# A change to a kernel

A Trainium2 kernel in raw Bass for eight cores. Each change is traced through the code before it is run; then its result is given, and at the end why.

## The inputs

From the reference program:

~~~python
kernel_name = 'mk_metaformer_d1_conv_nhwc512_r4_8652d1'
~~~

The reference program's inputs, by name, type and shape, before any split over the cores:

~~~text
x: float32 [32, 56, 56, 128]
L0_conv_w1: float32 [1, 1, 128, 64]
L0_conv_g1: float32 [64]
L0_conv_b1: float32 [64]
L0_conv_m1: float32 [64]
L0_conv_v1: float32 [64]
L0_conv_w2: float32 [3, 3, 2, 64]
L0_conv_g2: float32 [64]
L0_conv_b2: float32 [64]
L0_conv_m2: float32 [64]
L0_conv_v2: float32 [64]
L0_conv_w3: float32 [1, 1, 64, 128]
L0_conv_g3: float32 [128]
L0_conv_b3: float32 [128]
L0_conv_m3: float32 [128]
L0_conv_v3: float32 [128]
L0_ffn_Wa: float32 [3, 40, 40]
L0_ffn_ba: float32 [3, 40]
L0_ffn_Ws: float32 [3, 40, 40]
L0_ffn_bs: float32 [3, 40]
~~~

## The kernel

This version passes the check below. Parts that the changes do not touch are left out, as marked.

~~~python
from contextlib import ExitStack
import numpy as np
import concourse.bass as bass
from concourse import mybir
F32 = mybir.dt.float32
BF16 = mybir.dt.bfloat16
ALU = mybir.AluOpType
ACT = mybir.ActivationFunctionType
AX_X = mybir.AxisListType.X
P = 128
CORES = 8
BATCH_ALL, HEIGHT, WIDTH, C = 32, 56, 56, 128
BATCH = BATCH_ALL // CORES
CM = 64
HALF = CM // 2
PAIRS = BATCH // 2
NJ, NQ = 7, 8
NPAIR = (NJ + 1) // 2
NK, NO = 4, 2
RING = HEIGHT // (NK * NO)
GROUPS = PAIRS * RING
NT = NJ * P
NH = NT // NO
WPAD = 2
WROW = NJ * NQ * 2
WSLOT = WPAD + WROW
WLEN = RING * NK * WSLOT + 2 * WPAD
WIN_ROWS = (1, 2, 0, 3)
GE = 40
UNITS = 3
U0 = GE + 1
U1 = GE + 2
FW = 32
FB = UNITS * FW
NB = 3
NOUT = 6
YROWS = 32
YSTEP = 11
NIBBLE = 16
BN_EPS = 0.001
LN1_EPS, LN2_EPS = 1e-6, 1e-5
ROUND = float(2 ** 23)
BIG = float(2 ** 100)
F_NIB, F_HI, F_MID, F_LO, F_ONE, F_OFF = 0, 9, 15, 19, 21, 24
BEHIND = 5
ACT_TILES = 3
BASE_TILES, LAST_TILES, LAST = 1, 5, 4
LAST_FREE = 3
WARM = 6
KEEP_WARM = 5
STEPS = GROUPS + 12
FILLED, DRAINS = 6, 14
N_VAR = 1
N_LN = N_VAR + 4
N_RS = 3
N_FEAT = 17
F_READ = 5
N_POST = 10
K_ID, K_W16, K_IOTA, K_EPS, K_NHALF, K_PART = 0, 128, 176, 192, 206, 207
K_END = K_PART + 3
E_BN = K_END
E_W1 = E_BN + 4 * 4
EARLY = E_W1 + CM
# ... lines 64 to 68 left out
LATE = L_L2 + (2 * NB - 1) * YROWS
def build(nc, x, early, late, out):
    ctx = ExitStack()
    with ctx:
        def sb(name, shape, dt=F32):
            return ctx.enter_context(nc.sbuf_tensor(name, shape, dt))
        def sem(name):
            return ctx.enter_context(nc.semaphore(name))
# ... lines 77 to 84 left out
        l1_sb = late_sb[0:UNITS * U0, L_L1:L_L2].rearrange("p (s n) -> p s n", s=2)
        l2_sb = late_sb[0:UNITS * U1, L_L2:LATE].rearrange("p (b n) -> p b n", n=YROWS)
        warm = sb("warm", [P, 1])
        bn_scale = sb("bn_scale", [P, 4])
# ... lines 89 to 108 left out
        o_sb = sb("o_sb", [P, RING, NJ, C])
        feat = sb("feat", [P, RING, NB * FB], BF16)
        picks = sb("picks", [P, RING, NJ, 2])
        stats = sb("stats", [P, RING, 2, 2 * NPAIR, 3])
# ... lines 113 to 128 left out
        notadd = sb("notadd", [P, NJ])
        ft_sb = sb("ft_sb", [FB, 2, NB * P], BF16)
        h0_sb = sb("h0_sb", [UNITS * U0, 3, 4 * P])
        h1_sb = sb("h1_sb", [UNITS * U1, 5 * P])
        yt_sb = sb("yt_sb", [NB * YROWS, P])
        both = sb("both", [P, NJ, 3, 2])
        ysel = sb("ysel", [P, NJ, 3])
        yclip = sb("yclip", [P, NJ, 3])
        active = sb("active", [P, NJ])
        yround = sb("yround", [P, NJ, 2])
        target = sb("target", [P, NJ, 2])
        hot = sb("hot", [P, NJ, 2, NIBBLE])
        pt = ctx.enter_context(nc.psum_tensor("pt", [P, 1024], F32))
        p3 = ctx.enter_context(nc.psum_tensor("p3", [P, 1024], F32))
        p1 = ctx.enter_context(nc.psum_tensor("p1", [P, 512], F32))
        p2 = ctx.enter_context(nc.psum_tensor("p2", [P, 512], F32))
        ph0 = ctx.enter_context(nc.psum_tensor("ph0", [P, 512], F32))
        pm = ctx.enter_context(nc.psum_tensor("pm", [P, 512], F32))
        ph1 = pm
        pyt = p1[0:NB * YROWS, 0:P]
        py = pt[:, NT:NT + NB * YROWS]
        early_loaded = sem("early_loaded")
        late_loaded = sem("late_loaded")
        warm_ready = sem("warm_ready")
        x_loaded = [sem(f"x_loaded{v}") for v in range(RING)]
        rows_copied = [sem(f"rows_copied{v}") for v in range(RING)]
        out_stored = [sem(f"out_stored{v}") for v in range(RING)]
        bn_folded = sem("bn_folded")
        bn3_psum = sem("bn3_psum")
        setup_steps = sem("setup_steps")
        rings_cleared = sem("rings_cleared")
        stats1_taken = sem("stats1_taken")
# ... lines 161 to 167 left out
        c1_psum = sem("c1_psum")
        win_ready = sem("win_ready")
        c2_psum = sem("c2_psum")
        h2_ready = sem("h2_ready")
        c3_psum = sem("c3_psum")
        yc_ready = sem("yc_ready")
        x1_psum = sem("x1_psum")
        x1_ready = sem("x1_ready")
        feat_steps = sem("feat_steps")
        ft_psum = sem("ft_psum")
# ... lines 178 to 182 left out
        yt_psum = sem("yt_psum")
        yt_ready = sem("yt_ready")
        y_psum = sem("y_psum")
        base_ready = sem("base_ready")
# ... lines 187 to 191 left out
        N_SETUP = CONV3_SETUP + 9 + UNITS + 2
        N_BN = 5
        N_CLEARED = 6
        BN_SCALE1, BN_SCALE2, BN_SCALE3 = 0, 2, 3
        def at(g, count, stage, *part):
            if 0 <= g < count:
                stage(g, *part)
        def base_tiles(g):
            return LAST_TILES if g >= GROUPS - LAST else BASE_TILES
        def feature_rows(g):
            return (p2 if g >= GROUPS - LAST_FREE else ph0)[0:FB, 0:NB * P // 2].bitcast(BF16)
        def layer0_bank(g, c):
            return p3[:, 512:1024] if c == 1 and g >= GROUPS - LAST_FREE else ph0
        with nc.Block() as block:
            @block.sync
            def _(sp):
                def load(g):
                    pair, v = divmod(g, RING)
                    if g >= RING:
                        sp.wait_ge(x1_ready, g - RING + 1)
                    sp.dma_start(x_sb[:, v].rearrange("p j c -> p (j c)"), x[g]).then_inc(x_loaded[v], 16)
                def copy_rows(g):
                    pair, v = divmod(g, RING)
                    sp.wait_ge(win_ready, 2 * g + 2)
                    k = NK * v
                    n = NK - 1 if v == RING - 1 else NK
                    sp.dma_start(win[CM:CM + HALF, :, WSLOT * (k + 1):WSLOT * (k + 1 + n)],
                                 win[HALF:CM, :, WSLOT * k:WSLOT * (k + n)]).then_inc(rows_copied[v], 16)
                    n = 1 if v == 0 else 0
                    sp.dma_start(win[CM + HALF:P, :, WSLOT * (k - 1 + n):WSLOT * (k + NK - 1)],
                                 win[0:HALF, :, WSLOT * (k + n):WSLOT * (k + NK)]).then_inc(rows_copied[v], 16)
                def store(g):
                    pair, v = divmod(g, RING)
                    sp.wait_ge(post_steps, N_POST * (g + 1))
                    sp.dma_start(out[g], o_sb[:, v].rearrange("p j c -> p (j c)")).then_inc(out_stored[v], 16)
                for step in range(STEPS):
                    if step < FILLED:
                        at(step, GROUPS, load)
                        at(step - 4, GROUPS, copy_rows)
                    elif step < DRAINS:
                        at(step, GROUPS, load)
                        at(step - 4, GROUPS, copy_rows)
                        at(step - 11, GROUPS, store)
                    else:
                        at(step - 4, GROUPS, copy_rows)
                        at(step - 11, GROUPS, store)
                for v in range(RING):
                    sp.wait_ge(out_stored[v], 16 * PAIRS)
            @block.tensor
            def _(pe):
                def warm_up(_):
                    for n in range(WARM):
                        nc.tensor.matmul(pm[:].rearrange("p (n c) -> p n c", c=P), ones[:], ones[:, None, :].to_broadcast([P, 4, P]),
                                         start=True, stop=True)
                def keep_warm(_):
                    nc.tensor.matmul(pm[:, 0:2 * P].rearrange("p (n c) -> p n c", c=P), ones[:], ones[:, None, :].to_broadcast([P, 2, P]),
                                     start=True, stop=True)
# ... lines 249 to 251 left out
                def spread_conv3(_):
                    pe.wait_ge(setup_steps, BN3_DIAG)
                    nc.tensor.matmul(p3[:, 0:C], ones[:], diag[:], start=True, stop=True).then_inc(bn3_psum, 1)
                def transpose(g):
                    v = g % RING
                    pe.wait_ge(z_ready, g + 1)
                    pe.wait_ge(z_act_ready, g + 1)
                    if g >= 1:
                        pe.wait_ge(zt_ready, g)
                    shown = g - 8
                    if shown >= 0:
                        pe.wait_ge(post_steps, N_POST * shown + 1)
                    for j in range(NJ):
                        last = nc.tensor.transpose(pt[:, P * j:P * j + P], z_sb[:, v, j], ident)
                    last.then_inc(zt_psum, 1)
                def conv1(g):
                    v = g % RING
                    pe.wait_ge(zt_ready, g + 1)
                    if g >= 1:
                        pe.wait_ge(win_ready, 2 * g)
                    shown = min(g - 7, GROUPS - 1)
                    if shown >= 0:
                        pe.wait_ge(yt_ready, shown + 1)
                    for h in range(2):
                        for o in range(NO):
                            b = NO * h + o
                            last = nc.tensor.matmul(p1[32 * b:32 * b + 32, 0:NH].rearrange("p (j a) -> p j a", j=NJ),
                                                    w1_sb[:, HALF * h:HALF * h + HALF], zt_sb[:, v, :, 64 * o:64 * o + 64],
                                                    start=True, stop=True)
                    last.then_inc(c1_psum, 1)
                def conv2(g, dx):
                    pair, v = divmod(g, RING)
                    if dx == 0:
                        if g == 0:
                            pe.wait_ge(late_loaded, 16)
                        pe.wait_ge(win_ready, 2 * g + 2)
                        if v == 0:
                            pe.wait_ge(rows_copied[v], 32 * (pair + 1))
# ... lines 290 to 297 left out
                            b = NO * o + h
                            last = nc.tensor.matmul(p2[32 * b:32 * b + 32, 0:NH].rearrange("p (k a) -> p k a", k=NK),
                                                    v2_sb[:, h, dx + 1, HALF * o:HALF * o + HALF], rows,
                                                    start=(dx == 0), stop=(dx == -1))
                    if dx == -1:
                        last.then_inc(c2_psum, 1)
                def conv3(g):
                    pe.wait_ge(h2_ready, g + 1)
                    if g == 0:
                        pe.wait_ge(setup_steps, CONV3_SETUP)
                    if g >= 1:
                        pe.wait_ge(x1_ready, g)
                    for o in range(NO):
                        rows = slice(CM * o, CM * o + CM)
                        last = nc.tensor.matmul(p3[:, 512 * o:512 * o + NH], w3_sb[rows], h2_sb[rows], start=True, stop=True)
                    last.then_inc(c3_psum, 1)
                def turn_back(g):
                    pe.wait_ge(yc_ready, g + 1)
                    for j in range(NJ):
                        last = nc.tensor.transpose(p3[:, P * j:P * j + P], yc_sb[:, j], ident)
                    last.then_inc(x1_psum, 1)
                def features(g):
                    v = g % RING
                    pe.wait_ge(feat_steps, N_FEAT * (g + 1))
                    if g == 0:
# ... lines 323 to 326 left out
                    elif g >= 1:
                        pe.wait_ge(h0_ready, 3 * g)
                    for b in range(NB):
                        last = nc.tensor.transpose(feature_rows(g)[:, P * b:P * b + P], feat[:, v, FB * b:FB * b + FB], ident_bf[:])
                    last.then_inc(ft_psum, 1)
                def cols(c):
                    return (0, 2 * P) if c < 2 else (2 * P, P)
                def layer0(g, c):
                    v = g % RING
                    if c == 0:
                        pe.wait_ge(ft_ready, g + 1)
                    if c > 0 and g >= GROUPS - LAST_FREE:
                        if c == 1:
                            pe.wait_ge(x1_ready, GROUPS)
                        else:
                            pe.wait_ge(h0_ready, 3 * g + 1)
# ... lines 343 to 348 left out
                    last.then_inc(h0_psum, 1)
                def layer1(g, c):
                    if c == 0 and g >= 1:
                        pe.wait_ge(h1_ready, 2 * g)
                    if c == 2:
                        pe.wait_ge(h1_ready, 2 * g + 1)
                    pe.wait_ge(h0_ready, 3 * g + c + 1)
                    lo, n = cols(c)
                    first = 2 * P if c == 1 else 0
                    for p in range(2):
                        last = nc.tensor.matmul(ph1[0:UNITS * U1, first:first + n], l1_sb[:, p], h0_sb[:, c, n * p:n * p + n],
                                                start=(p == 0), stop=(p == 1))
                    last.then_inc(h1_psum, 1)
                def layer2(g):
                    v = g % RING
                    pe.wait_ge(h1_ready, 2 * g + 2)
                    if g >= 1:
                        pe.wait_ge(yt_ready, g)
                    newest = min(g + 6, GROUPS - 1)
                    if newest >= 0:
                        pe.wait_ge(win_ready, 2 * (newest + 1))
                    for c, b in ((0, 0), (0, 1), (2, 2), (1, 0), (1, 1)):
                        w = l2_sb[:, 2 * b + (c if b < 2 else 0)]
                        last = nc.tensor.matmul(pyt[YROWS * b:YROWS * (b + 1)], w, h1_sb[:, 2 * P * c + P * (b % 2):2 * P * c + P * (b % 2) + P],
                                                start=(c != 1), stop=(c != 0), skip_group_check=True)
                    last.then_inc(yt_psum, 1)
                def outputs(g):
                    v = g % RING
                    pe.wait_ge(yt_ready, g + 1)
                    if g >= 1:
                        pe.wait_ge(post_steps, N_POST * (g - 1) + 1)
                    t = min(g + 7, GROUPS - 1)
                    if t >= 0:
                        pe.wait_ge(zt_ready, t + 1)
                    nc.tensor.transpose(py, yt_sb[:], ident[0:NB * YROWS, 0:NB * YROWS]).then_inc(y_psum, 1)
                for step in range(STEPS):
                    if step < FILLED:
                        at(step - 2, GROUPS, transpose)
                        at(step - 5, GROUPS, conv2, 0)
                        at(step - 5, GROUPS, conv2, 1)
                        at(step - 3, 1, spread_conv3)
                        at(step - 5, GROUPS, conv2, -1)
                        at(step - 2, KEEP_WARM, keep_warm)
                        at(step - 2, GROUPS, conv1)
                        at(step - 5, GROUPS, conv3)
                    elif step < DRAINS:
                        at(step - 5, GROUPS, conv2, 0)
                        at(step - 6, GROUPS, turn_back)
                        at(step - 8, GROUPS, features)
                        at(step - 9, GROUPS, layer1, 2)
                        at(step - 10, GROUPS, outputs)
                        at(step - 5, GROUPS, conv2, 1)
                        at(step - 8, GROUPS, layer0, 0)
                        at(step - 5, GROUPS, conv2, -1)
                        at(step - 2, GROUPS, transpose)
                        at(step - 8, GROUPS, layer1, 0)
                        at(step - 8, GROUPS, layer0, 1)
                        at(step - 9, GROUPS, layer2)
                        at(step - 2, KEEP_WARM, keep_warm)
                        at(step - 5, GROUPS, conv3)
                        at(step - 2, GROUPS, conv1)
                        at(step - 8, GROUPS, layer0, 2)
                        at(step - 8, GROUPS, layer1, 1)
                    else:
                        at(step - 8, GROUPS, features)
                        at(step - 5, GROUPS, conv2, 0)
                        at(step - 6, GROUPS, turn_back)
                        at(step - 10, GROUPS, outputs)
                        at(step - 9, GROUPS, layer1, 2)
                        at(step - 8, GROUPS, layer0, 0)
                        at(step - 5, GROUPS, conv2, 1)
                        at(step - 2, GROUPS, transpose)
                        at(step - 5, GROUPS, conv2, -1)
                        at(step - 8, GROUPS, layer0, 1)
                        at(step - 9, GROUPS, layer2)
                        at(step - 8, GROUPS, layer1, 0)
                        at(step - 5, GROUPS, conv3)
                        at(step - 2, GROUPS, conv1)
                        at(step - 8, GROUPS, layer0, 2)
                        at(step - 8, GROUPS, layer1, 1)
            @block.scalar
            def _(act):
                act.dma_start(early_sb[:], early).then_inc(early_loaded, 16)
                act.dma_start(late_sb[:], late).then_inc(late_loaded, 16)
                act.wait_ge(warm_ready, 1)
                nc.scalar.activation(warm[:], warm[:], ACT.Sqrt)
                def zt_out(g):
                    v = g % RING
                    act.wait_ge(zt_psum, g + 1)
                    if g >= RING:
                        act.wait_ge(c1_psum, g - RING + 1)
                        act.wait_ge(yc_ready, g - RING + 1)
                    nc.scalar.copy(zt_sb[:, v].rearrange("p j t -> p (j t)"), pt[:, 0:NT]).then_inc(zt_ready, 1)
                def win_out(g, h):
                    v = g % RING
                    if h == 0:
# ... lines 445 to 451 left out
                    dst = win[0:CM, h, WSLOT * NK * v:WSLOT * NK * (v + 1)].rearrange("p (k a) -> p k a", a=WSLOT)[:, :, WPAD:]
                    nc.scalar.activation(dst, p1[block, 0:NH].rearrange("p (a k) -> p k a", k=NK), ACT.Relu,
                                         scale=bn_scale[block, BN_SCALE1 + h:BN_SCALE1 + h + 1],
                                         bias=bn_bias[block, BN_SCALE1 + h:BN_SCALE1 + h + 1]).then_inc(win_ready, 1)
                def h2_out(g):
                    v = g % RING
                    act.wait_ge(c2_psum, g + 1)
                    if g >= 1:
                        act.wait_ge(c3_psum, g)
                    nc.scalar.activation(h2_sb[:].rearrange("p (j a k) -> p j a k", j=NJ, k=NK),
                                         p2[:, 0:NH].rearrange("p (k j a) -> p j a k", k=NK, j=NJ), ACT.Relu,
                                         scale=bn_scale[:, BN_SCALE2:BN_SCALE2 + 1],
                                         bias=bn_bias[:, BN_SCALE2:BN_SCALE2 + 1]).then_inc(h2_ready, 1)
                def normalise_act(g, part):
                    v = g % RING
                    if part == 0:
                        act.wait_ge(rs_steps, N_RS * (g + 1))
                        if g >= RING:
                            act.wait_ge(zt_psum, g - RING + 1)
                    for j in range(1) if part == 0 else range(1, ACT_TILES):
                        last = nc.scalar.activation(z_sb[:, v, j], x_sb[:, v, j], ACT.Identity,
                                                    scale=rs_sb[:, v, 0, j:j + 1], bias=rs_sb[:, v, 1, j:j + 1])
                    if part == 1:
                        last.then_inc(z_act_ready, 1)
                def base_act(g, part):
                    v = g % RING
                    w = (v + BEHIND) % RING
                    if part == 0:
                        act.wait_ge(rs_steps, N_RS * (g + BEHIND + 1))
                        act.wait_ge(feat_steps, N_FEAT * g + F_READ)
                    half = (base_tiles(g) + 1) // 2
                    for j in range(half) if part == 0 else range(half, base_tiles(g)):
                        nc.scalar.activation(o_sb[:, v, j], o_sb[:, v, j], ACT.Identity,
                                             scale=rs_sb[:, w, 2, NJ + j:NJ + j + 1],
                                             bias=rs_sb[:, w, 1, NJ + j:NJ + j + 1]).then_inc(base_act_ready, 1)
                def ft_out(g):
                    v = g % RING
                    act.wait_ge(ft_psum, g + 1)
                    if g >= 2:
                        act.wait_ge(h0_psum, 3 * (g - 1))
                    nc.scalar.copy(ft_sb[:, g % 2], feature_rows(g)).then_inc(ft_ready, 1)
                def h0_out(g, c):
                    v = g % RING
                    n = 4 * P if c < 2 else 2 * P
                    act.wait_ge(h0_psum, 3 * g + c + 1)
                    if g >= 1:
                        act.wait_ge(h1_psum, 3 * (g - 1) + c + 1)
                    nc.scalar.activation(h0_sb[:, c, 0:n], layer0_bank(g, c)[0:UNITS * U0, 0:n], ACT.Relu).then_inc(h0_ready, 1)
                def h1_out(g, part):
                    lo, n = ((0, 4 * P), (4 * P, P))[part]
                    act.wait_ge(h1_psum, 3 * g + 2 + part)
                    if g >= 1:
                        act.wait_ge(yt_psum, g)
                    nc.scalar.activation(h1_sb[:, lo:lo + n], ph1[0:UNITS * U1, 0:n], ACT.Relu).then_inc(h1_ready, 1)
                def yt_out(g):
                    v = g % RING
                    act.wait_ge(yt_psum, g + 1)
                    if g >= 1:
                        act.wait_ge(y_psum, g)
                    nc.scalar.copy(yt_sb[:], pyt).then_inc(yt_ready, 1)
                def roots(n):
                    w = n % RING
                    act.wait_ge(ln_steps, N_LN * n + N_VAR)
                    nc.scalar.activation(std[:], veps[:, w], ACT.Sqrt).then_inc(std_ready, 1)
                for step in range(STEPS):
                    if step < FILLED:
                        at(step - 2, GROUPS, normalise_act, 0)
                        at(step - 2, GROUPS, normalise_act, 1)
                        at(step - 1, GROUPS + BEHIND, roots)
                        at(step - 3, GROUPS, win_out, 0)
                        at(step - 3, GROUPS, win_out, 1)
                        at(step - 2, GROUPS, zt_out)
                        at(step - 5, GROUPS, h2_out)
                    elif step < DRAINS:
                        at(step - 2, GROUPS, normalise_act, 0)
                        at(step - 9, GROUPS, h1_out, 0)
                        at(step - 2, GROUPS, normalise_act, 1)
                        at(step - 8, GROUPS, ft_out)
                        at(step - 3, GROUPS, win_out, 0)
                        at(step - 9, GROUPS, h1_out, 1)
                        at(step - 3, GROUPS, win_out, 1)
                        at(step - 8, GROUPS, h0_out, 0)
                        at(step - 5, GROUPS, h2_out)
                        at(step - 8, GROUPS, base_act, 0)
                        at(step - 8, GROUPS, base_act, 1)
                        at(step - 2, GROUPS, zt_out)
                        at(step - 1, GROUPS + BEHIND, roots)
                        at(step - 9, GROUPS, yt_out)
                        at(step - 8, GROUPS, h0_out, 1)
                        at(step - 8, GROUPS, h0_out, 2)
                    else:
                        at(step - 3, GROUPS, win_out, 0)
                        at(step - 8, GROUPS, base_act, 0)
                        at(step - 8, GROUPS, base_act, 1)
                        at(step - 9, GROUPS, h1_out, 0)
                        at(step - 8, GROUPS, ft_out)
                        at(step - 2, GROUPS, normalise_act, 0)
                        at(step - 2, GROUPS, normalise_act, 1)
                        at(step - 9, GROUPS, h1_out, 1)
                        at(step - 8, GROUPS, h0_out, 0)
                        at(step - 3, GROUPS, win_out, 1)
                        at(step - 5, GROUPS, h2_out)
                        at(step - 2, GROUPS, zt_out)
                        at(step - 1, GROUPS + BEHIND, roots)
                        at(step - 8, GROUPS, h0_out, 1)
                        at(step - 9, GROUPS, yt_out)
                        at(step - 8, GROUPS, h0_out, 2)
            @block.gpsimd
            def _(pool):
                nc.gpsimd.memset(ones[:], 1.0).then_inc(rings_cleared, 1)
                pads = win[:, :, WSLOT:-WSLOT - 2 * WPAD].rearrange("p h (k a) -> p h k a", a=WSLOT)[:, :, :, 0:WPAD]
                nc.gpsimd.memset(pads, 0.0).then_inc(rings_cleared, 1)
                nc.gpsimd.memset(win[:, :, 0:WSLOT], 0.0).then_inc(rings_cleared, 1)
                nc.gpsimd.memset(win[:, :, -WSLOT - 2 * WPAD:], 0.0).then_inc(rings_cleared, 1)
                nc.gpsimd.memset(feat[:], 0.0).then_inc(rings_cleared, 1)
                nc.gpsimd.memset(l0_sb[:], 0.0).then_inc(rings_cleared, 1)
                pool.wait_ge(early_loaded, 16)
                gain, shift, mean, var = (bn_sb[:, n] for n in range(4))
                nc.gpsimd.tensor_scalar(bn_tmp[:], var, 1.0, BN_EPS, ALU.mult, ALU.add).then_inc(bn_folded, 1)
                pool.wait_ge(bn_folded, 1)
# ... lines 572 to 578 left out
                def scales(n):
                    w = n % RING
                    pool.wait_ge(ln_steps, N_LN * (n + 1))
                    nc.gpsimd.tensor_scalar(rs_sb[:, w, 3].rearrange("p (n j) -> p n j", n=2), stats[:, w, :, 0:NJ, 1], -1.0, 1.0,
                                            ALU.mult, ALU.mult).then_inc(rs_steps, 1)
                    nc.gpsimd.tensor_scalar(rs_sb[:, w, 2], rs_sb[:, w, 0], 1.0, 1.0, ALU.mult, ALU.add).then_inc(rs_steps, 1)
                    pool.wait_ge(rs_steps, N_RS * n + 1)
                    nc.gpsimd.tensor_tensor(rs_sb[:, w, 1], rs_sb[:, w, 0], rs_sb[:, w, 3], ALU.mult).then_inc(rs_steps, 1)
# ... lines 587 to 599 left out
                def normalise(g):
                    v = g % RING
                    pool.wait_ge(rs_steps, N_RS * (g + 1))
                    if g >= RING:
                        pool.wait_ge(zt_psum, g - RING + 1)
                    pool.nop(nofuse=True)
                    for j in range(ACT_TILES, NJ):
                        last = nc.gpsimd.tensor_scalar(z_sb[:, v, j], x_sb[:, v, j], rs_sb[:, v, 0, j:j + 1],
                                                       rs_sb[:, v, 1, j:j + 1], ALU.mult, ALU.add)
                    last.then_inc(z_ready, 1)
# ... lines 610 to 623 left out
            def _(dve):
# ... lines 625 to 628 left out
                def fold_conv3(_):
                    dve.wait_ge(bn_folded, N_BN)
                    nc.vector.tensor_scalar(diag[:], ident, bn_scale[:, BN_SCALE3:BN_SCALE3 + 1], None, ALU.mult).then_inc(setup_steps, 1)
                def split_conv3(_):
                    dve.wait_ge(late_loaded, 16)
                    dve.wait_ge(bn3_psum, 1)
                    nc.vector.tensor_tensor(w3_sb[:], w3_raw, p3[:, 0:C], ALU.mult).then_inc(setup_steps, 1)
                def split_layer0(_):
                    k = CONV3_SETUP
# ... lines 638 to 665 left out
                def pair_of(tiles, i):
                    if 2 * i + 1 < NJ:
                        return tiles[:, 2 * i:2 * i + 2].rearrange("p t c -> p c t")
                    return tiles[:, 2 * i, :, None].to_broadcast([P, C, 2])
                def stats1(g, i):
                    pair, v = divmod(g, RING)
                    if i == 0:
                        dve.wait_ge(x_loaded[v], 16 * (pair + 1))
                    last = nc.vector.bn_stats(stats[:, v, 0, 2 * i:2 * i + 2].rearrange("p t s -> p (t s)"), pair_of(x_sb[:, v], i))
                    if i == NPAIR - 1:
                        last.then_inc(stats1_taken, 1)
                def stats2(g, i):
                    v = g % RING
                    if i == 0:
                        dve.wait_ge(x1_ready, g + 1)
                    last = nc.vector.bn_stats(stats[:, (v + BEHIND) % RING, 1, 2 * i:2 * i + 2].rearrange("p t s -> p (t s)"),
                                              pair_of(o_sb[:, v], i))
                    if i == NPAIR - 1:
                        last.then_inc(stats2_taken, 1)
                def moments(n):
                    w = n % RING
                    dve.wait_ge(stats1_taken, min(n, GROUPS - 1) + 1)
                    if n >= BEHIND:
                        dve.wait_ge(stats2_taken, n - BEHIND + 1)
                    if n >= RING:
                        dve.wait_ge(z_ready, n - RING + 1)
                        dve.wait_ge(z_act_ready, n - RING + 1)
                    nc.vector.scalar_tensor_tensor(veps[:, w].rearrange("p (n j) -> p n j", n=2), stats[:, w, :, 0:NJ, 2], 1.0 / C,
                                                   eps.rearrange("p (n j) -> p n j", n=2), ALU.mult, ALU.add).then_inc(ln_steps, 1)
                def inverse(n, part):
                    w = n % RING
                    k = N_LN * n + N_VAR
# ... lines 698 to 713 left out
                def residual(g, part):
                    pair, v = divmod(g, RING)
                    if part == 0:
                        dve.wait_ge(c3_psum, g + 1)
                        for o in range(NO):
                            last = nc.vector.scalar_tensor_tensor(yc_sb[:, :, 64 * o:64 * o + 64],
                                                                  p3[:, 512 * o:512 * o + NH].rearrange("p (j a) -> p j a", j=NJ),
                                                                  bn_bias[:, BN_SCALE3:BN_SCALE3 + 1], zt_sb[:, v, :, 64 * o:64 * o + 64],
                                                                  ALU.add, ALU.add)
                        last.then_inc(yc_ready, 1)
                    else:
                        dve.wait_ge(x1_psum, g + 1)
                        if g >= RING:
                            dve.wait_ge(out_stored[v], 16 * pair)
                        nc.vector.scalar_tensor_tensor(o_sb[:, v].rearrange("p j c -> p (j c)"), p3[:, 0:NT], 0.0,
                                                       x_sb[:, v].rearrange("p j c -> p (j c)"),
                                                       ALU.max, ALU.add).then_inc(x1_ready, 1)
                def features(g, part):
                    v = g % RING
                    w = (v + BEHIND) % RING
# ... lines 734 to 736 left out
                    def spread(ap, n):
                        return ap[:, :, :, None].to_broadcast([P, NJ, ap.shape[2], n])
                    def each(ap, n):
                        return ap[:, :, None].to_broadcast([P, NJ, n])
# ... lines 741 to 769 left out
                    elif part == 4:
                        dve.wait_ge(feat_steps, k + 7)
                        nc.vector.tensor_reduce(best[:], hits[:].rearrange("p t (a n) -> p t a n", n=NIBBLE), AX_X, ALU.min).then_inc(feat_steps, 1)
                        dve.wait_ge(feat_steps, k + 8)
                        nc.vector.tensor_copy(f[:, :, F_MID:F_LO].rearrange("p t (a n) -> p t a n", n=2), spread(rest[:], 2)).then_inc(feat_steps, 1)
# ... lines 775 to 783 left out
                    else:
# ... lines 785 to 788 left out
                        nc.vector.tensor_scalar(f[:, :, F_OFF:F_OFF + 2], m, -1.0, 1.0, ALU.mult, ALU.add).then_inc(feat_steps, 1)
                def post(g, part):
                    v = g % RING
                    k = N_POST * g
# ... lines 793 to 801 left out
                    elif part == 2:
                        dve.wait_ge(post_steps, k + 3)
                        nc.vector.tensor_scalar(yclip[:], ysel[:], 0.0, float(NIBBLE - 1), ALU.max, ALU.min).then_inc(post_steps, 1)
                    elif part == 3:
                        dve.wait_ge(post_steps, k + 4)
# ... lines 807 to 827 left out
                for step in range(STEPS):
                    if step < FILLED:
                        at(step - 3, GROUPS + BEHIND, inverse, 0)
                        at(step - 3, GROUPS + BEHIND, inverse, 1)
                        at(step - 3, GROUPS + BEHIND, inverse, 2)
                        at(step - 3, GROUPS + BEHIND, inverse, 3)
                        at(step - 2, GROUPS, stats1, 1)
                        at(step - 2, GROUPS, stats1, 2)
                        at(step - 2, GROUPS, stats1, 3)
                        at(step - 4, 1, fold_conv3)
                        at(step - 2, GROUPS + BEHIND, moments)
                        at(step - 1, GROUPS, stats1, 0)
                    elif step < DRAINS:
                        at(step - 12, GROUPS, post, 5)
                        at(step - 7, 1, split_layer0)
                        at(step - 3, GROUPS + BEHIND, inverse, 0)
                        at(step - 12, GROUPS, post, 6)
                        at(step - 2, GROUPS, stats1, 1)
                        at(step - 3, GROUPS + BEHIND, inverse, 1)
                        at(step - 12, GROUPS, post, 7)
                        at(step - 3, GROUPS + BEHIND, inverse, 2)
                        at(step - 9, GROUPS, features, 3)
                        at(step - 3, GROUPS + BEHIND, inverse, 3)
                        at(step - 12, GROUPS, post, 8)
                        at(step - 6, 1, split_conv3)
                        at(step - 7, GROUPS, residual, 0)
                        at(step - 9, GROUPS, features, 4)
                        at(step - 9, GROUPS, features, 5)
                        at(step - 9, GROUPS, features, 6)
                        at(step - 2, GROUPS, stats1, 2)
                        at(step - 2, GROUPS, stats1, 3)
                        at(step - 7, GROUPS, residual, 1)
                        at(step - 11, GROUPS, post, 0)
                        at(step - 7, GROUPS, stats2, 0)
                        at(step - 11, GROUPS, post, 1)
                        at(step - 7, GROUPS, stats2, 1)
                        at(step - 11, GROUPS, post, 2)
                        at(step - 7, GROUPS, stats2, 2)
                        at(step - 11, GROUPS, post, 3)
                        at(step - 7, GROUPS, stats2, 3)
                        at(step - 11, GROUPS, post, 4)
                        at(step - 1, GROUPS, stats1, 0)
                        at(step - 2, GROUPS + BEHIND, moments)
                        at(step - 8, GROUPS, features, 0)
                        at(step - 8, GROUPS, features, 1)
                        at(step - 8, GROUPS, features, 2)
                    else:
                        at(step - 9, GROUPS, features, 3)
                        at(step - 3, GROUPS + BEHIND, inverse, 0)
                        at(step - 7, GROUPS, residual, 0)
                        at(step - 9, GROUPS, features, 4)
                        at(step - 3, GROUPS + BEHIND, inverse, 1)
                        at(step - 9, GROUPS, features, 5)
                        at(step - 3, GROUPS + BEHIND, inverse, 2)
                        at(step - 2, GROUPS, stats1, 1)
                        at(step - 9, GROUPS, features, 6)
                        at(step - 3, GROUPS + BEHIND, inverse, 3)
                        at(step - 12, GROUPS, post, 5)
                        at(step - 7, GROUPS, residual, 1)
                        at(step - 12, GROUPS, post, 6)
                        at(step - 12, GROUPS, post, 7)
                        at(step - 12, GROUPS, post, 8)
                        at(step - 11, GROUPS, post, 0)
                        at(step - 2, GROUPS, stats1, 2)
                        at(step - 7, GROUPS, stats2, 0)
                        at(step - 2, GROUPS, stats1, 3)
                        at(step - 1, GROUPS, stats1, 0)
                        at(step - 7, GROUPS, stats2, 1)
                        at(step - 11, GROUPS, post, 1)
                        at(step - 7, GROUPS, stats2, 2)
                        at(step - 11, GROUPS, post, 2)
                        at(step - 7, GROUPS, stats2, 3)
                        at(step - 11, GROUPS, post, 3)
                        at(step - 2, GROUPS + BEHIND, moments)
                        at(step - 11, GROUPS, post, 4)
                        at(step - 8, GROUPS, features, 0)
                        at(step - 8, GROUPS, features, 1)
                        at(step - 8, GROUPS, features, 2)
def _constants():
    k = np.zeros((P, K_END), np.float32)
    k[:, K_ID:K_ID + P] = np.eye(P)
    k[:, K_W16:K_W16 + 48] = np.tile(np.arange(-16, 0), 3)
    k[:, K_IOTA:K_IOTA + 16] = np.arange(1, 17)
    k[:, K_EPS:K_EPS + NJ] = LN1_EPS
    k[:, K_EPS + NJ:K_EPS + 2 * NJ] = LN2_EPS
    k[:, K_NHALF] = -0.5
    for row, part in _feature_parts():
        for t in range(UNITS):
            k[FW * t + row, K_PART + part] = 1.0
    return k
def _feature_parts():
    rows = [(F_NIB + 3 * a + n, n) for a in range(3) for n in range(3)]
    rows += [(F_HI + 3 * a + n, n) for a in range(2) for n in range(3)]
    rows += [(F_MID + 2 * a + n, n) for a in range(2) for n in range(2)]
    rows += [(F_LO + a, 0) for a in range(2)]
    rows += [(F_ONE + n, n) for n in range(3)]
    rows += [(F_OFF + a, 0) for a in range(2)]
    return rows
# ... lines 926 to 943 left out
def _place(inputs):
# ... lines 945 to 947 left out
    for n, part in enumerate("gbmv"):
        p1, p2, p3 = f[part + "1"], f[part + "2"], f[part + "3"]
        bn[:, n, 0] = np.tile(p1[:HALF], 4)
        bn[:, n, 1] = np.tile(p1[HALF:], 4)
        bn[:, n, 2] = np.tile(p2, 2)
        bn[:, n, 3] = p3
    v2 = np.zeros((4, HALF, 2, 3, NO, HALF), np.float32)
    for row in range(4):
# ... lines 956 to 961 left out
    l0 = np.tile(_layer0(W, bias).transpose(2, 0, 1, 3), (UNITS, 1, 1, 1))
    l1 = np.zeros((UNITS, U0, 2, UNITS, U1), np.float32)
    l2 = np.zeros((UNITS, U1, 2 * NB - 1, YROWS), np.float32)
    for p in range(2):
        for t in range(UNITS):
# ... lines 967 to 969 left out
        def head(t, m, row, which):
            l2[t, :GE, m, row] = W[p][2][which]
            l2[t, GE + p, m, row] = bias[p][2][which]
        last = GE - 1
        for j in range(NJ):
            b, t = divmod(j, UNITS)
            row = YSTEP * j - YROWS * b + p
            if b < NB - 1:
                head(t, 2 * b, row, 25)
                head(t, 2 * b + 1, row + 2, 25)
# ... lines 980 to 988 left out
    w3 = np.tile(f["w3"].reshape(CM, C), (NO, 1))
# ... lines 990 to 992 left out
IMAGE_DIMS = (PAIRS, 2, RING, NK, NO, NJ, NQ, C)
GROUP_ORDER = (0, 2, 4, 6, 1, 3, 5, 7)
def _to_groups(images):
    return np.ascontiguousarray(images.reshape(IMAGE_DIMS).transpose(GROUP_ORDER)).reshape(GROUPS, P, NT)
def _from_groups(groups):
    dims = [IMAGE_DIMS[d] for d in GROUP_ORDER]
    return groups.reshape(dims).transpose(np.argsort(GROUP_ORDER)).reshape(BATCH, HEIGHT, WIDTH, C)
def kernel(**inputs):
    import concourse.bacc as bacc
    from concourse.bass_utils import run_bass_kernel_spmd as run
    nc = bacc.Bacc("TRN2", target_bir_lowering=False, num_devices=CORES)
    weights = {f"{n}_dram": a for n, a in _place({n: a for n, a in inputs.items() if n != "x"}).items()}
    x = np.asarray(inputs["x"]).reshape(CORES, BATCH, HEIGHT, WIDTH, C)
    per_core = [{"x_dram": _to_groups(x[core]), **weights} for core in range(CORES)]
    args = [nc.dram_tensor(n, a.shape, mybir.dt.from_np(a.dtype), kind="ExternalInput").ap() for n, a in per_core[0].items()]
    args.append(nc.dram_tensor("out_dram", (GROUPS, P, NT), F32, kind="ExternalOutput").ap())
    build(nc, *args)
    results = run(nc, per_core, core_ids=list(range(CORES))).results
    return np.concatenate([_from_groups(r["out_dram"]) for r in results], axis=0)
~~~

## The check

Each version is built for the chip and then run in the instruction-level simulator with its race detector on. The run must end, and the outputs must be finite and agree with the reference within bounds. A version can fail by a data race, a semaphore race, a deadlock, NaN or inf, wrong values, a read of memory that it has not written, or a refusal by the build. The simulator fills memory that was never written with NaN and refuses most reads of bytes that still belong to an earlier tile.

## Change 1, to the kernel above

~~~diff
--- before.py
+++ after.py
@@ -391,39 +391,40 @@
                         at(step - 2, KEEP_WARM, keep_warm)
                         at(step - 2, GROUPS, conv1)
                         at(step - 5, GROUPS, conv3)
+                        at(step - 5, GROUPS, turn_back)
                     elif step < DRAINS:
+                        at(step - 8, GROUPS, features)
+                        at(step - 10, GROUPS, outputs)
+                        at(step - 9, GROUPS, layer1, 2)
+                        at(step - 2, GROUPS, transpose)
+                        at(step - 8, GROUPS, layer0, 0)
                         at(step - 5, GROUPS, conv2, 0)
-                        at(step - 6, GROUPS, turn_back)
-                        at(step - 8, GROUPS, features)
-                        at(step - 9, GROUPS, layer1, 2)
-                        at(step - 10, GROUPS, outputs)
                         at(step - 5, GROUPS, conv2, 1)
-                        at(step - 8, GROUPS, layer0, 0)
                         at(step - 5, GROUPS, conv2, -1)
-                        at(step - 2, GROUPS, transpose)
-                        at(step - 8, GROUPS, layer1, 0)
-                        at(step - 8, GROUPS, layer0, 1)
                         at(step - 9, GROUPS, layer2)
                         at(step - 2, KEEP_WARM, keep_warm)
+                        at(step - 2, GROUPS, conv1)
                         at(step - 5, GROUPS, conv3)
-                        at(step - 2, GROUPS, conv1)
+                        at(step - 8, GROUPS, layer0, 1)
+                        at(step - 8, GROUPS, layer1, 0)
+                        at(step - 5, GROUPS, turn_back)
                         at(step - 8, GROUPS, layer0, 2)
                         at(step - 8, GROUPS, layer1, 1)
                     else:
                         at(step - 8, GROUPS, features)
-                        at(step - 5, GROUPS, conv2, 0)
-                        at(step - 6, GROUPS, turn_back)
                         at(step - 10, GROUPS, outputs)
                         at(step - 9, GROUPS, layer1, 2)
+                        at(step - 2, GROUPS, transpose)
                         at(step - 8, GROUPS, layer0, 0)
+                        at(step - 5, GROUPS, conv2, 0)
                         at(step - 5, GROUPS, conv2, 1)
-                        at(step - 2, GROUPS, transpose)
                         at(step - 5, GROUPS, conv2, -1)
+                        at(step - 9, GROUPS, layer2)
+                        at(step - 2, GROUPS, conv1)
+                        at(step - 5, GROUPS, conv3)
                         at(step - 8, GROUPS, layer0, 1)
-                        at(step - 9, GROUPS, layer2)
                         at(step - 8, GROUPS, layer1, 0)
-                        at(step - 5, GROUPS, conv3)
-                        at(step - 2, GROUPS, conv1)
+                        at(step - 5, GROUPS, turn_back)
                         at(step - 8, GROUPS, layer0, 2)
                         at(step - 8, GROUPS, layer1, 1)
             @block.scalar
@@ -515,47 +516,47 @@
                     nc.scalar.activation(std[:], veps[:, w], ACT.Sqrt).then_inc(std_ready, 1)
                 for step in range(STEPS):
                     if step < FILLED:
-                        at(step - 2, GROUPS, normalise_act, 0)
-                        at(step - 2, GROUPS, normalise_act, 1)
                         at(step - 1, GROUPS + BEHIND, roots)
-                        at(step - 3, GROUPS, win_out, 0)
-                        at(step - 3, GROUPS, win_out, 1)
                         at(step - 2, GROUPS, zt_out)
+                        at(step - 1, GROUPS, normalise_act, 0)
+                        at(step - 1, GROUPS, normalise_act, 1)
+                        at(step - 2, GROUPS, win_out, 0)
+                        at(step - 2, GROUPS, win_out, 1)
                         at(step - 5, GROUPS, h2_out)
                     elif step < DRAINS:
-                        at(step - 2, GROUPS, normalise_act, 0)
-                        at(step - 9, GROUPS, h1_out, 0)
-                        at(step - 2, GROUPS, normalise_act, 1)
                         at(step - 8, GROUPS, ft_out)
-                        at(step - 3, GROUPS, win_out, 0)
                         at(step - 9, GROUPS, h1_out, 1)
-                        at(step - 3, GROUPS, win_out, 1)
+                        at(step - 2, GROUPS, zt_out)
                         at(step - 8, GROUPS, h0_out, 0)
+                        at(step - 1, GROUPS + BEHIND, roots)
+                        at(step - 9, GROUPS, base_act, 0)
+                        at(step - 9, GROUPS, base_act, 1)
+                        at(step - 1, GROUPS, normalise_act, 0)
                         at(step - 5, GROUPS, h2_out)
-                        at(step - 8, GROUPS, base_act, 0)
-                        at(step - 8, GROUPS, base_act, 1)
-                        at(step - 2, GROUPS, zt_out)
-                        at(step - 1, GROUPS + BEHIND, roots)
+                        at(step - 1, GROUPS, normalise_act, 1)
                         at(step - 9, GROUPS, yt_out)
+                        at(step - 2, GROUPS, win_out, 0)
+                        at(step - 2, GROUPS, win_out, 1)
                         at(step - 8, GROUPS, h0_out, 1)
                         at(step - 8, GROUPS, h0_out, 2)
+                        at(step - 8, GROUPS, h1_out, 0)
                     else:
-                        at(step - 3, GROUPS, win_out, 0)
-                        at(step - 8, GROUPS, base_act, 0)
-                        at(step - 8, GROUPS, base_act, 1)
-                        at(step - 9, GROUPS, h1_out, 0)
                         at(step - 8, GROUPS, ft_out)
-                        at(step - 2, GROUPS, normalise_act, 0)
-                        at(step - 2, GROUPS, normalise_act, 1)
                         at(step - 9, GROUPS, h1_out, 1)
+                        at(step - 2, GROUPS, zt_out)
                         at(step - 8, GROUPS, h0_out, 0)
-                        at(step - 3, GROUPS, win_out, 1)
+                        at(step - 1, GROUPS + BEHIND, roots)
+                        at(step - 9, GROUPS, base_act, 0)
+                        at(step - 9, GROUPS, base_act, 1)
+                        at(step - 1, GROUPS, normalise_act, 0)
                         at(step - 5, GROUPS, h2_out)
-                        at(step - 2, GROUPS, zt_out)
-                        at(step - 1, GROUPS + BEHIND, roots)
+                        at(step - 1, GROUPS, normalise_act, 1)
+                        at(step - 9, GROUPS, yt_out)
+                        at(step - 2, GROUPS, win_out, 0)
+                        at(step - 2, GROUPS, win_out, 1)
                         at(step - 8, GROUPS, h0_out, 1)
-                        at(step - 9, GROUPS, yt_out)
                         at(step - 8, GROUPS, h0_out, 2)
+                        at(step - 8, GROUPS, h1_out, 0)
             @block.gpsimd
             def _(pool):
                 nc.gpsimd.memset(ones[:], 1.0).then_inc(rings_cleared, 1)
~~~

### Trace

1. The diff, in order.
 - PE, filled branch: adds `turn_back(step - 5)` after conv3 (p3, yc_ready, x1_psum).
 - PE, middle and late branches: reorders everything; `turn_back` moves from step - 6 to step - 5, after conv3, layer0(.,1) and layer1(.,0). It touches pt, p1, p2, p3, ph0 and pm.
 - ACT, filled: `normalise_act` moves from step - 2 to step - 1, `win_out` from step - 3 to step - 2; `roots` and `zt_out` go first.
 - ACT, middle and late: the same shifts; `base_act` moves from step - 8 to step - 9; `h1_out(.,0)` from step - 9 to step - 8, now last; `normalise_act(.,0)` stands before `h2_out`.
 - The DVE, Pool and SP lists are untouched. No buffer, shape or semaphore is new.

2. Constants. BATCH = 32 // 8 = 4, PAIRS = 2, RING = 56 // 8 = 7, GROUPS = 14, STEPS = 26. N_LN = 5, N_RS = 3. Steps are only labels per engine; the order comes from each queue and the waits.

3. Filled `turn_back`. Does turn_back(0) at PE step 5 block something that residual(0,0) needs? It waits yc_ready 1, from DVE step 7. That needs c3_psum 1 from conv3(0), just ahead on PE. conv3(0) needs h2_out(0), ACT step 5, behind roots(4), zt_out(3) and normalise_act(4). roots(4) needs moments(4), DVE step 6. zt_out(3) needs transpose(3), PE step 5, ahead of turn_back. normalise_act(4) needs inverse(4), DVE step 7, which the middle DVE list places before residual(0,0). The printed waits are satisfiable.

4. p3 under `turn_back`. It writes p3[:, 0:896], both banks conv3 wrote. It waits yc_ready g+1, incremented after residual part 0's reads. conv3(g+1) waits `x1_ready, g` with its own g one higher, so residual(g,1) has read p3 first. That ordering holds.

5. pt and py. In the middle list outputs(step - 10) precedes transpose(step - 2). outputs waits zt_ready for t = g + 7 = step - 3, so ACT has read pt. transpose waits post_steps for shown = step - 10, so post part 0's increment comes first. At step 12: outputs(2) waits zt_ready 10; transpose(10) waits post_steps 21. Closed by those two waits, subject to post's omitted lines.

6. p1 and pyt. layer2(g) waits win_ready 2(g+7), that is win_out(g+6), ACT step g + 8; layer2(g) is PE step g + 9. conv1(g+7) at that same PE step waits yt_ready g+1. yt_out(g) is ACT step g + 9 and needs only layer2(g), which is ahead of conv1. No cycle between these two.

7. pm with `h1_out(.,0)` moved. Is h1_ready counting broken? ACT issues h1_out(g,0) at step g + 8 and h1_out(g,1) at g + 9, then h1_out(g+1,0): counts 2g+1, 2g+2, 2g+3. layer1(g,2) waits 2g+1 and layer1(g+1,0) waits 2g+2. h1_out(g,0) needs h1_psum 3g+2 from layer1(g,1), last in PE step g + 8. This agrees.

8. `base_act` one step later: base_act(g) at ACT step g + 9 needs rs_steps 3(g+6). normalise_act(g+7) at ACT step g + 8 has already waited for more. Rows 1 and 2 of its slot of rs_sb, which base_act reads, are next rewritten by scales(g+12), which needs roots(g+12), later on the ACT queue. Ordered.

9. `normalise_act` one step earlier, middle trip. It executes `act.wait_ge(rs_steps, N_RS * (g + 1))`, and scales(g) on Pool first does `pool.wait_ge(ln_steps, N_LN * (n + 1))`. So ACT step s needs group s - 1's whole ln chain: moments plus inverse parts 0 to 3, at DVE step s + 2. Take s = 10: inverse(9) at DVE step 12. The middle list has inverse parts 0 to 3 before residual(5,0). h2_out(5), which residual(5,0) needs through conv3(5), stands at ACT step 10 just after normalise_act(9,0). So inverse finishes, normalise_act(9,0) proceeds, then h2_out(5). It works because inverse precedes residual.

10. Does the same hold once DVE enters its late list, at step 14? That list begins features 3, inverse 0, `at(step - 7, GROUPS, residual, 0)`, features 4, inverse 1, and so on. At step 14 it reads features(5,3), inverse(11,0), residual(7,0), features(5,4), inverse(11,1), features(5,5), inverse(11,2), then later inverse(11,3). residual(7,0) waits c3_psum 8, which only conv3(7) raises.

11. conv3(7) is PE step 12 and begins with `pe.wait_ge(h2_ready, g + 1)`, that is h2_ready 8, raised only by h2_out(7). ACT step 12 is in the new middle list: ft_out(4), h1_out(3,1), zt_out(10), h0_out(4,0), roots(11), base_act(3) twice, normalise_act(11,0), h2_out(7). normalise_act(11,0) waits rs_steps 36 ahead of h2_out(7) on the same queue. The Trainium skill's PSUM page says ScalarE and VectorE queues are strict FIFO, so neither engine passes its blocked entry.

12. Can rs_steps reach 36 without inverse(11,1)? The three increments of scales(11) all stand behind ln_steps 60. After moments(11) at DVE step 13 the count is 56; the four remaining come from inverse(11,0..3). inverse's body is partly left out, but N_LN = N_VAR + 4 with four parts, three of them behind residual(7,0), leaves 60 out of reach. moments(12) is at DVE step 14, still later. No other printed line supplies it.

13. The old order is a useful comparison for the cycle: at ACT step 12 it waited for normalise_act(10), whose inverse(10) is DVE step 13, before residual(7,0). In the new order the request is for group 11, one DVE step later. The closed loop is normalise_act(11,0) → scales(11) → inverse(11,1..3) → residual(7,0) → conv3(7) → h2_out(7) → normalise_act(11,0).

14. Something earlier? Late reuse of p2 and p3 by features and layer0 starts at g = 11, PE step 19, beyond the stall. z_sb, zt_sb and h2_sb retain their zt_psum, c1_psum/yc_ready and c3_psum waits. `std` is safe: roots(n+1) waits moments(n+1), which follows inverse(n) on DVE. win_out's and layer0's omitted waits cannot be judged.

15. Weighing: the loop in step 13 involves only fixed queue orders and semaphores, so it is met on every schedule. No earlier race appears in the printed lines. The forecast is that the run gets through the early groups and then stops for ever with ACT at normalise_act(11,0), DVE at residual(7,0) and PE at or before conv3(7).

Verdict before the run: it deadlocks (chance of passing: 3 in 100).

### Result

The version deadlocked.

~~~text
DeadlockException: Deadlock detected!
simulate(): machine quiescent with 36 timeline(s) still parked — deadlock:
  core 0 I-108: parked on SemWait { wait: SyncWait { sync_type: semaphore, id: 157, ant_name: Some("post_steps"), wait_mode: sem_ge_imm, wait_value: Some(30), wait_reg: None }, receive_overhead_ns: 0 }
  core 0 I-1567: parked on SemWait { wait: SyncWait { sync_type: semaphore, id: 132, ant_name: Some("rs_steps"), wait_mode: sem_ge_imm, wait_value: Some(36), wait_reg: None }, receive_overhead_ns: 4 }
  core 0 I-2073: parked on SemWait { wait: SyncWait { sync_type: semaphore, id: 130, ant_name: Some("ln_steps"), wait_mode: sem_ge_imm, wait_value: Some(60), wait_reg: None }, receive_overhead_ns: 35 }
  core 0 I-2735: parked on SemWait { wait: SyncWait { sync_type: semaphore, id: 140, ant_name: Some("c3_psum"), wait_mode: sem_ge_imm, wait_value: Some(8), wait_reg: None }, receive_overhead_ns: 7 }
[cut]
~~~

## Trying a fix

Steps 10 to 13 found this loop. `rs_steps` 36 is ACT's `normalise_act(11, 0)`, `ln_steps` 60 is Pool's `scales(11)`, `c3_psum` 8 is DVE's `residual(7, 0)`, and `post_steps` 30 is SP's `store(2)`, a bystander. The message is cut. Only the late DVE list delays `inverse`.

~~~diff
--- before.py
+++ after.py
@@ -876,12 +876,12 @@
                         at(step - 9, GROUPS, features, 3)
                         at(step - 3, GROUPS + BEHIND, inverse, 0)
+                        at(step - 3, GROUPS + BEHIND, inverse, 1)
+                        at(step - 3, GROUPS + BEHIND, inverse, 2)
+                        at(step - 3, GROUPS + BEHIND, inverse, 3)
                         at(step - 7, GROUPS, residual, 0)
                         at(step - 9, GROUPS, features, 4)
-                        at(step - 3, GROUPS + BEHIND, inverse, 1)
                         at(step - 9, GROUPS, features, 5)
-                        at(step - 3, GROUPS + BEHIND, inverse, 2)
                         at(step - 2, GROUPS, stats1, 1)
                         at(step - 9, GROUPS, features, 6)
-                        at(step - 3, GROUPS + BEHIND, inverse, 3)
                         at(step - 12, GROUPS, post, 5)
                         at(step - 7, GROUPS, residual, 1)
~~~

All four parts of `inverse(n)` now precede `residual(n - 4, 0)` in the late list, as in the middle one, so `scales(n)` can release `normalise_act(n, 0)` before `h2_out(n - 4)` and `yt_out(n - 8)` are needed. The filled list already runs the four parts together, and no count changes. The remaining risk is the left-out Pool order: late Pool work ahead of `scales` could wait for DVE work behind `residual`. A pass is more likely than not. Chance of passing: 74 in 100.

The patched version passed the check.

The run confirms that `inverse` parts 1 to 3 behind `residual(7, 0)` held the loop: moving them in front, with no wait loosened, lets every group finish in the simulator; the patched version was not run on a chip. The patch cures the fault and keeps the whole change. It gives up the late alternation of `inverse` with `features` parts 4 to 6. The feared late Pool order caused no failure. Placing ACT's `normalise_act` after `h2_out` and `yt_out` would be another place, unproven.

## Why change 1 failed

The rule comes from the code's semaphore waits on in-order queues: what a blocked entry waits for must not depend on work queued behind it. The late DVE list also stands in the passing kernel. There ACT step 12 asks only for group 10, whose inverse, at DVE step 13, precedes `residual(7, 0)`, at DVE step 14. A chip would hang too, since the cycle is semaphore waits on in-order queues (not run).

The trace in hindsight. Steps 9 to 13 decided it, though step 9 needs the correction below. On PE, `conv1(10)` already stands ahead of `conv3(7)`, waiting for yt_ready 4 from `yt_out(3)`, also behind `normalise_act(11, 0)`; the trace does not name this second path.

Step 6, "needs only layer2(g)": false; yt_out(g) also waits `y_psum, g`, from outputs(g-1), ahead of layer2(g) in the same PE step, and it stands behind normalise_act(g+8,0) on ACT. The step's win_ready 2(g+7) holds only up to g = 7, because `newest` is capped at GROUPS - 1.

Step 8, "normalise_act(g+7) at ACT step g + 8 has already waited": true for g = 0 to 6 only; with 14 groups none exists for g = 7 to 13, where base_act's own rs_steps wait serves.

Step 9, "moments plus inverse parts 0 to 3, at DVE step s + 2": moments(s-1) stands at s + 1; only inverse is at s + 2.

Step 12 inferred inverse's four increments from N_LN, with the body partly left out; the parked ln_steps wait agrees, and so does the patched version's pass. Step 5 rested on post's left-out lines; the patched version showed no fault there.

To carry over. When a software-pipelined stage is moved earlier on one in-order queue, trace its producers in every phase list of the other engines, especially at the first step of a new phase, for a producer placed behind an instruction that needs work queued after the moved stage.
